# A change to a kernel

A Trainium2 kernel in raw Bass. Each change is traced through the code before it is run; then its result is given, and at the end why.

## The inputs

From the reference program:

~~~python
kernel_name = 'mk_adj_resnorm_d2_adj_r2_5184ae'
_drawn_inputs = setup_inputs
def setup_inputs(seed: int=0):
    np.random.seed(seed)
    _w = jnp.asarray
    def _rec_inputs():
        import jax
        import jax.numpy as jnp
        _gk = jax.random.key(seed)
        x = -0.0002928 + 1 * jax.random.normal(jax.random.fold_in(_gk, 1), (4096, 256), jnp.float32)
        _a = jax.random.bernoulli(jax.random.fold_in(_gk, 2), 0.000976562, (4096, 4096))
        adj = _a.astype(jnp.int32)
        return (x, adj)
    x, adj = _rec_inputs()
    def _L0_gnn_setup():
        import jax, jax.numpy as jnp
        import numpy as np
        N = 4096
        D_IN = 256
        D_OUT = 256
        key = jax.random.key(seed)
        k1, k2, k3, k4 = jax.random.split(key, 4)
        node_feats = jax.random.normal(k1, (N, D_IN), dtype=jnp.float32)
        adj_matrix = jax.random.randint(k2, (N, N), 0, 2, dtype=jnp.int32)
        w_self = jax.random.normal(k3, (D_OUT, D_IN), dtype=jnp.float32) * D_IN ** (-0.5)
        w_neigh = jax.random.normal(k4, (D_OUT, D_IN), dtype=jnp.float32) * D_IN ** (-0.5)
        return {'node_feats': node_feats, 'adj_matrix': adj_matrix, 'w_self': w_self, 'w_neigh': w_neigh}
    _L0_gnn_all = _L0_gnn_setup()
    _L0_gnn_in = {k: v for k, v in _L0_gnn_all.items() if k in ('w_self', 'w_neigh')}
    del _L0_gnn_all
    def _L1_gnn_setup():
        import jax, jax.numpy as jnp
        import numpy as np
        N, D_IN, D_OUT = (4096, 256, 256)
        key = jax.random.key(seed)
        ks = jax.random.split(key, 8)
        scale_in = 1.0 / np.sqrt(D_IN)
        scale_cat = 1.0 / np.sqrt(2 * D_OUT)
        return {'x': jax.random.normal(ks[0], (N, D_IN), dtype=jnp.float32), 'adj': jax.random.randint(ks[1], (N, N), 0, 2, dtype=jnp.int32), 'W_self': jax.random.uniform(ks[2], (D_IN, D_OUT), jnp.float32, -scale_in, scale_in), 'b_self': jax.random.uniform(ks[3], (D_OUT,), jnp.float32, -scale_in, scale_in), 'W_nb': jax.random.uniform(ks[4], (D_IN, D_OUT), jnp.float32, -scale_in, scale_in), 'b_nb': jax.random.uniform(ks[5], (D_OUT,), jnp.float32, -scale_in, scale_in), 'W_comb': jax.random.uniform(ks[6], (2 * D_OUT, D_OUT), jnp.float32, -scale_cat, scale_cat), 'b_comb': jax.random.uniform(ks[7], (D_OUT,), jnp.float32, -scale_cat, scale_cat)}
    _L1_gnn_all = _L1_gnn_setup()
    _L1_gnn_in = {k: v for k, v in _L1_gnn_all.items() if k in ('W_self', 'b_self', 'W_nb', 'b_nb', 'W_comb', 'b_comb')}
    del _L1_gnn_all
    return {'x': x, 'adj': adj, 'L0_gnn_w_self': _L0_gnn_in['w_self'], 'L0_gnn_w_neigh': _L0_gnn_in['w_neigh'], 'L1_gnn_W_self': _L1_gnn_in['W_self'], 'L1_gnn_b_self': _L1_gnn_in['b_self'], 'L1_gnn_W_nb': _L1_gnn_in['W_nb'], 'L1_gnn_b_nb': _L1_gnn_in['b_nb'], 'L1_gnn_W_comb': _L1_gnn_in['W_comb'], 'L1_gnn_b_comb': _L1_gnn_in['b_comb']}
def setup_inputs(seed=0):
    import zlib
    import numpy as np
    out = dict(_drawn_inputs(seed))
    spreads = {}
    factors = {'L1_gnn_b_self': 6.279, 'L1_gnn_b_nb': 5.302, 'L1_gnn_b_comb': 3.203}
    for name, (base, spread) in spreads.items():
        noise = np.random.default_rng([zlib.crc32(name.encode()), seed]).standard_normal(out[name].shape)
        drawn = base * np.exp(spread * noise) if base else spread * noise
        out[name] = jnp.asarray(drawn.astype(out[name].dtype))
    for name, factor in factors.items():
        out[name] = (out[name] * factor).astype(out[name].dtype)
    return out
~~~

## The kernel

This version passes the check below. Parts that the changes do not touch are left out, as marked.

~~~python
from contextlib import ExitStack
import concourse.bass as bass
from concourse import mybir
from concourse.alu_op_type import AluOpType as ALU
ACT = mybir.ActivationFunctionType
F32 = mybir.dt.float32
F16 = mybir.dt.float16
BF16 = mybir.dt.bfloat16
FP8 = mybir.dt.float8e4
AX = mybir.AxisListType
I32 = mybir.dt.int32
U8 = mybir.dt.uint8
P = 128
N = 4096
D = 256
DH = D // P
IW = 512
GROUPS = N // IW
TPG = IW // P
JT = N // P
CT = 2
CHUNKS = JT // CT
SLOTS = 4
MORE = 3
EARLY = 5
GD = TPG * D
TURN_BEHIND = {1: [2, 3], 2: [4], 3: [5], 4: [6], 5: [7], 8: [8], 9: [9]}
PRODUCT_BEHIND = {1: [2], 2: [3], 3: [4], 4: [5], 5: [6], 6: [7]}
FOLD_AT, MAXIMA_AT, BIAS_AT = 7, 10, 12
LATER = {0: (4, 5, 6), 1: (7,)}
AHEAD = 6
SPLIT_BEHIND = {0: (9, 12, 14), 1: (10, 13, 15), 2: (11, 14, 15), 3: (12, 15, 15), 4: (13, 15, 15), 5: (15, 15, 15),
                6: (15, 15, 15)}
FINAL_ORDER = [GROUPS - 1, 0] + list(range(GROUPS - 2, 0, -1))
RSQRT_SEED = float(0x5F1FFFF9)
RSQRT_GAIN, RSQRT_TERM = 0.703952253, 2.38924456
SCALE = 2.0 ** 11
Y_DOWN = 2.0 ** -16
EPS = 1e-5
SREP = 32
BN = 6
MANTISSA = 23
INV_STEPS = 11
def build(nc, adjT, xtile, xT, xcol, w0T, wnT, wsT, wbT, wc, bcol, bcomb, ident_d, comb_d, sel_d, out):
    with ExitStack() as ctx:
        def sb(name, shape, dt):
            return ctx.enter_context(nc.sbuf_tensor(name, shape, dt))
        def sem(name):
            return ctx.enter_context(nc.semaphore(name))
# ... lines 50 to 52 left out
        ROW32 = JT * IW // 4
        def quarter(g, q):
            return part32[:, g * ROW32 + q * GD:g * ROW32 + (q + 1) * GD]
        yhl = sb("yhl", [P, JT * 2 * D], F16)
# ... lines 57 to 62 left out
        spare = sb("spare", [P, GD], F32)
        x1T_hi = [sb("x1T_hi%d" % p, [P, 2 * D], F16) for p in range(2)]
        x1T_lo = [sb("x1T_lo%d" % p, [P, 2 * D], F16) for p in range(2)]
        x_turned = {g: quarter(4, g - EARLY) for g in range(EARLY, GROUPS)}
        x_in = [quarter(5, 3)] + [quarter(6, e) for e in range(4)] + [quarter(0, 1), quarter(4, 1), quarter(5, 1)]
        x1 = [spare[:, :], quarter(7, 2), quarter(0, 0), x0T[:, :], quarter(3, 1)] + x_in[EARLY:]
        own = [quarter(7, 3)] + [selfs[:, :]] * (GROUPS - 1)
# ... lines 70 to 72 left out
        w0 = sb("w0", [P, DH * D], F32)
# ... lines 74 to 78 left out
        wnsum = sb("wnsum", [P, D], F32)
        biasb = sb("biasb", [P, D], F32)
        ident = sb("ident", [P, P], F32)
        comb = sb("comb", [P, 2], F32)
        xs = sb("xs", [P, JT * SREP], BF16)
        xc = sb("xc", [P, JT], F32)
        srow = sb("srow", [P, IW], F32)
        sdeg = sb("sdeg", [P, 2 * TPG], F32)
        scol = sb("scol", [P, TPG], F32)
        dmax = sb("dmax", [P, TPG], F32)
        rdeg = sb("rdeg", [P, TPG], F32)
# ... lines 90 to 97 left out
        def in_raw(words):
            start, raw_at[0] = raw_at[0], raw_at[0] + words
            return raw[:, start:start + words]
# ... lines 101 to 106 left out
        def bank(name):
            return ctx.enter_context(nc.psum_tensor(name, [P, IW], F32))
        work = [bank("work0"), bank("work1")]
        acc0 = [bank("acc0_0"), bank("acc0_1")]
        L4, L5, T, Sb = bank("L4"), bank("L5"), bank("T"), bank("S")
        L0_BANK = {g: {5: acc0, 6: work}.get(g, [L4, L5]) for g in range(GROUPS)}
        L1_BANK = [L4, T, L5, L4]
        TP_BANK = [T, L5]
        END_BANKS = {GROUPS - 1: work, 0: acc0, 6: [L4, L5], 5: [T, Sb], 4: work, 3: acc0, 2: [L4, L5]}
        LAST_BANKS = [T, Sb, work[0], work[1]]
        def of_tile(banks, k):
            return banks[k // 2][:, (k % 2) * D:(k % 2 + 1) * D]
        names = """w0_in comb_in xc_in wn_in ident_in raw_in bcomb_in ones_set prep xs_ready
            turned xT_taken l0_ready l0_taken wprod_ready wprod_taken wmax_ready wsum_ready wscale_steps
            wscale_ready wparts_ready bcs_ready bias_steps biasb_ready mask_ready s_ready srow_ready comb_ready
            comb_taken scol_ready dmax_ready rdeg_ready nb_scale_ready pre_ready u_ready st_ready mv_ready
            inv_steps rstd_ready x1_ready tp_ready x1hi_ready x1lo_ready l1_ready yhi_ready ylo_ready l1_taken
            row_ready row0_ready own_ready own_moved fin_ready v_ready z_ready st2_ready mv2_ready
            rstd2_ready shift_ready act_out out_ready out_done""".split()
        S = {n: sem(n) for n in names}
        adj_in = [sem("adj%d" % k) for k in range(SLOTS + MORE)]
        xT_got = {g: sem("xT_got%d" % g) for g in range(EARLY, GROUPS)}
        x_got = [sem("x_got%d" % g) for g in range(GROUPS)]
        def slot_of(n):
            wide = EARLY * CHUNKS
            return n % (SLOTS + MORE) if n < wide else n % SLOTS
        def uses(n):
            return [m for m in range(n + 1) if slot_of(m) == slot_of(n)]
        block = ctx.enter_context(nc.Block())
        @block.sync
        def _(sp):
            def load(chunk, slot):
                sp.dma_start(stage[slot], adjT[chunk]).then_inc(adj_in[slot], 16)
            load(0, 0)
            sp.dma_start(x_in[0], xtile[0]).then_inc(x_got[0], 16)
            sp.dma_start(ident[:, :], ident_d).then_inc(S["ident_in"], 16)
            sp.dma_start(w0[:, :], w0T).then_inc(S["w0_in"], 16)
            for n in range(1, GROUPS * CHUNKS):
                if len(uses(n)) > 1:
                    sp.wait_ge(S["mask_ready"], uses(n)[-2] + 1)
                load(n, slot_of(n))
            for n, g in enumerate(FINAL_ORDER[:-1]):
                for h in range(2):
                    sp.wait_ge(S["act_out"], TPG * n + 2 * h + 2)
                    sp.dma_start(out[g][:, h * 2 * D:(h + 1) * 2 * D], x1_end[g][:, h * 2 * D:(h + 1) * 2 * D]
                                 ).then_inc(S["out_done"], 16)
            g = FINAL_ORDER[-1]
            for k in range(TPG):
                sp.wait_ge(S["out_ready"], k + 1)
                sp.dma_start(out[g][:, k * D:(k + 1) * D], x1_end[g][:, k * D:(k + 1) * D]
                             ).then_inc(S["out_done"], 16)
            sp.wait_ge(S["out_done"], 16 * (2 * (GROUPS - 1) + TPG))
        @block.gpsimd
        def _(pool):
            pool.dma_start(xc[:, :], xcol).then_inc(S["xc_in"], 16)
            pool.dma_start(x_in[1], xtile[1]).then_inc(x_got[1], 16)
            pool.dma_start(wn_r, wnT).then_inc(S["wn_in"], 16)
            pool.dma_start(x_in[2], xtile[2]).then_inc(x_got[2], 16)
            pool.dma_start(comb[:, :], comb_d).then_inc(S["comb_in"], 16)
            pool.dma_start(x_in[3], xtile[3]).then_inc(x_got[3], 16)
            for dst, src in ((ws_r, wsT), (wb_r, wbT), (wc_r, wc), (bc_r, bcol)):
                pool.dma_start(dst, src).then_inc(S["raw_in"], 16)
            pool.dma_start(biasb[:, :], bcomb[0:1, :].broadcast_to((P, D))).then_inc(S["bcomb_in"], 16)
            pool.dma_start(x_in[4], xtile[4]).then_inc(x_got[4], 16)
            for g in range(EARLY, GROUPS):
                pool.dma_start(x_turned[g], xT[g]).then_inc(xT_got[g], 16)
            pool.wait_ge(S["row0_ready"], 4)
            pool.dma_start(x_in[5], xtile[5]).then_inc(x_got[5], 16)
            pool.wait_ge(S["row_ready"], 4)
            pool.dma_start(x_in[6], xtile[6]).then_inc(x_got[6], 16)
            pool.wait_ge(S["row_ready"], 5)
            pool.dma_start(x_in[7], xtile[7]).then_inc(x_got[7], 16)
            pool.wait_ge(S["l1_taken"], TPG)
            nc.gpsimd.tensor_copy(own_end[0], own[0]).then_inc(S["own_moved"], 1)
            pool.wait_ge(S["row0_ready"], 6)
            pool.wait_ge(S["tp_ready"], 4)
            nc.gpsimd.tensor_copy(x1_end[1], x1[1]).then_inc(S["own_moved"], 1)
        @block.scalar
        def _(act):
            def convert(g, c):
                n = g * CHUNKS + c
                act.wait_ge(adj_in[slot_of(n)], 16 * len(uses(n)))
                o = (g * JT + c * CT) * IW
                nc.scalar.activation(mask8[:, o:o + CT * IW], stage[slot_of(n)], ACT.Sign, saturate=False
                                     ).then_inc(S["mask_ready"], 1)
            def x1_high(g):
                for p in range(2):
                    act.wait_ge(S["tp_ready"], 2 * g + p + 1)
                    nc.scalar.copy(x1T_hi[p][:, :], TP_BANK[p][:, :]).then_inc(S["x1hi_ready"], 1)
            def y_high(g, tiles):
                for k in tiles:
                    t = g * TPG + k
                    act.wait_ge(S["l1_ready"], t + 1)
                    nc.scalar.activation(yhl[:, 2 * t * D:2 * t * D + D], L1_BANK[k][:, D:2 * D], ACT.Copy,
                                         scale=Y_DOWN).then_inc(S["yhi_ready"], 1)
            for g in range(GROUPS):
                if g == EARLY - 1:
                    act.wait_ge(S["l0_ready"], 2 * GROUPS)
                if g == GROUPS - 3:
                    act.wait_ge(S["x1_ready"], TPG)
                if g == GROUPS - 2:
                    act.wait_ge(S["x1_ready"], TPG * EARLY)
                if g == GROUPS - 1:
                    act.wait_ge(S["biasb_ready"], 1)
                    act.wait_ge(S["wparts_ready"], 4)
                for c in range(CHUNKS):
                    if g == GROUPS - 1 and c == CHUNKS // 2:
                        act.wait_ge(S["own_moved"], 2)
                    convert(g, c)
                    if g >= 1:
                        split, first, last = SPLIT_BEHIND[g - 1]
                        if c == split:
                            x1_high(g - 1)
                        if c == first:
                            y_high(g - 1, (0, 1))
                        if c == last:
                            y_high(g - 1, (2, 3))
            x1_high(GROUPS - 1)
            y_high(GROUPS - 1, range(TPG))
            for n, g in enumerate(FINAL_ORDER[:-1]):
                act.wait_ge(S["shift_ready"], n + 1)
                for k in range(TPG):
                    z = x1_end[g][:, k * D:(k + 1) * D]
                    nc.scalar.activation(z, z, ACT.Identity, bias=shift[n % 2][:, k:k + 1],
                                         scale=rstd2[n % 2][:, k:k + 1]).then_inc(S["act_out"], 1)
        @block.vector
        def _(dve):
# ... lines 234 to 238 left out
            nc.vector.tensor_copy(xsv[:, 0, :], xc[:, :]).then_inc(S["prep"], 1)
            dve.wait_ge(S["prep"], 2)
            nc.vector.tensor_tensor(xc[:, :], xc[:, :], xsv[:, 0, :], ALU.subtract).then_inc(S["prep"], 1)
            dve.wait_ge(S["prep"], 3)
            nc.vector.tensor_copy(xsv[:, 1, :], xc[:, :]).then_inc(S["prep"], 1)
            dve.wait_ge(S["prep"], 4)
            nc.vector.tensor_tensor(xc[:, :], xc[:, :], xsv[:, 1, :], ALU.subtract).then_inc(S["prep"], 1)
            dve.wait_ge(S["prep"], 5)
            nc.vector.tensor_copy(xsv[:, 2, :], xc[:, :]).then_inc(S["xs_ready"], 1)
            nc.vector.memset(xsv[:, 3, :], 1.0).then_inc(S["xs_ready"], 1)
            def take_xT(n):
                dve.wait_ge(S["turned"], n + 1)
                if n >= 2:
                    dve.wait_ge(S["l0_ready"], n - 1)
                half = n % 2
                nc.vector.tensor_copy(x0T[:, :].rearrange("p (h i) -> p h i", h=DH)[:, :, half * D:(half + 1) * D],
                                      work[half][:, :].rearrange("p (h i) -> p h i", h=DH)
                                      ).then_inc(S["xT_taken"], 1)
            def take_l0(g, half):
                dve.wait_ge(S["l0_ready"], 2 * g + half + 1)
                nc.vector.tensor_copy(l0_32[:, g * GD + half * 2 * D:g * GD + (half + 1) * 2 * D],
                                      L0_BANK[g][half][:, :]).then_inc(S["l0_taken"], 1)
            def degrees(g):
                dve.wait_ge(S["s_ready"], g + 1)
                for k in range(TPG):
                    nc.vector.tensor_copy(srow[:, k * P:(k + 1) * P], Sb[:, k * P:(k + 1) * P]
                                          ).then_inc(S["srow_ready"], 1)
                dve.wait_ge(S["comb_ready"], g + 1)
                nc.vector.tensor_copy(sdeg[:, :], L1_BANK[1][:, 0:2 * TPG]).then_inc(S["comb_taken"], 1)
                dve.wait_ge(S["comb_taken"], g + 1)
                sv = sdeg[:, :].rearrange("p (k c) -> p c k", c=2)
                nc.vector.scalar_tensor_tensor(out=scol[:, :], in0=sv[:, 1, :], scalar=0.0, in1=sv[:, 0, :],
                                               op0=ALU.is_gt, op1=ALU.mult).then_inc(S["scol_ready"], 1)
            def neighbour_scale(g):
                sv = sdeg[:, :].rearrange("p (k c) -> p c k", c=2)
                nc.vector.tensor_scalar(dmax[:, :], sv[:, 1, :], 1.0, None, ALU.max).then_inc(S["dmax_ready"], 1)
                dve.wait_ge(S["dmax_ready"], g + 1)
                nc.vector.reciprocal(rdeg[:, :], dmax[:, :]).then_inc(S["rdeg_ready"], 1)
                dve.wait_ge(S["rdeg_ready"], g + 1)
                nc.vector.tensor_scalar(nb_scale[:, g * TPG:(g + 1) * TPG], rdeg[:, :], wunscale[:, 1:2], 1 / Y_DOWN,
                                        ALU.mult, ALU.mult).then_inc(S["nb_scale_ready"], 1)
            inv_calls = [0]
            def inv_std(var, scale, width, gain, eps, done):
# ... lines 282 to 284 left out
                ve_, sd_, r0_, r1_, rt_ = (b[:, 0:width] for b in (ve, sd, r0, r1, rt))
                nc.vector.tensor_scalar(ve_, var, eps, None, ALU.add).then_inc(steps, 1)
                dve.wait_ge(steps, at + 1)
                nc.vector.tensor_scalar(r0_.bitcast(I32), ve_.bitcast(I32), -0.5, RSQRT_SEED,
                                        ALU.mult, ALU.add).then_inc(steps, 1)
                nc.vector.tensor_scalar(sd_, ve_, -0.5, None, ALU.mult).then_inc(steps, 1)
                for m, (r, scaled, factor) in enumerate(((r0_, r1_, 2 * RSQRT_GAIN), (r1_, scale, 1.5 * gain))):
                    at_m = at + 3 + 4 * m
# ... lines 293 to 306 left out
            def chain(g):
                degrees(g)
                x = x_in[g]
                dve.wait_ge(S["scol_ready"], g + 1)
                dve.wait_ge(S["l0_taken"], 2 * g + 2)
                for k in range(TPG):
                    pre = l0_32[:, g * GD + k * D:g * GD + (k + 1) * D]
                    nc.vector.scalar_tensor_tensor(out=pre, in0=wnsum[:, :], scalar=scol[:, k:k + 1], in1=pre,
                                                   op0=ALU.mult, op1=ALU.add).then_inc(S["pre_ready"], 1)
                dve.wait_ge(x_got[g], 16)
                for k in range(TPG):
                    dve.wait_ge(S["pre_ready"], g * TPG + k + 1)
                    nc.vector.scalar_tensor_tensor(out=x[:, k * D:(k + 1) * D],
                                                   in0=l0_32[:, g * GD + k * D:g * GD + (k + 1) * D], scalar=0.0,
                                                   in1=x[:, k * D:(k + 1) * D], op0=ALU.max, op1=ALU.add
                                                   ).then_inc(S["u_ready"], 1)
                for k in range(TPG):
                    dve.wait_ge(S["u_ready"], g * TPG + k + 1)
                    nc.vector.bn_stats(stats[:, k * BN:(k + 1) * BN], x[:, k * D:(k + 1) * D]).then_inc(S["st_ready"], 1)
                for k in range(TPG):
                    dve.wait_ge(S["st_ready"], g * TPG + k + 1)
                    nc.vector.bn_aggr(mv[:, 2 * k:2 * k + 2], stats[:, k * BN:(k + 1) * BN]).then_inc(S["mv_ready"], 1)
                dve.wait_ge(S["mv_ready"], (g + 1) * TPG)
                inv_std(mv[:, :].rearrange("p (k c) -> p c k", c=2)[:, 1, :], rstd[:, :], TPG, SCALE, EPS,
                        S["rstd_ready"])
                dve.wait_ge(S["rstd_ready"], g + 1)
                if g == 2:
                    dve.wait_ge(S["row0_ready"], 2)
                elif g == 3:
                    dve.wait_ge(S["l0_ready"], 2 * EARLY)
                elif g == 4:
                    dve.wait_ge(S["row_ready"], 3)
                for k in range(TPG):
                    nc.vector.tensor_scalar(x1[g][:, k * D:(k + 1) * D], x[:, k * D:(k + 1) * D],
                                            mv[:, 2 * k:2 * k + 1], rstd[:, k:k + 1], ALU.subtract, ALU.mult
                                            ).then_inc(S["x1_ready"], 1)
            def split_x1(g):
                for p in range(2):
                    dve.wait_ge(S["x1hi_ready"], 2 * g + p + 1)
                    nc.vector.tensor_tensor(x1T_lo[p][:, :], TP_BANK[p][:, :], x1T_hi[p][:, :], ALU.subtract
                                            ).then_inc(S["x1lo_ready"], 1)
            def take_l1(g):
                for k in range(TPG):
                    t = g * TPG + k
                    dve.wait_ge(S["yhi_ready"], t + 1)
                    nc.vector.scalar_tensor_tensor(out=yhl[:, (2 * t + 1) * D:(2 * t + 2) * D],
                                                   in0=L1_BANK[k][:, D:2 * D], scalar=Y_DOWN,
                                                   in1=yhl[:, 2 * t * D:(2 * t + 1) * D],
                                                   op0=ALU.mult, op1=ALU.subtract).then_inc(S["ylo_ready"], 1)
                    nc.vector.scalar_tensor_tensor(out=own[g][:, k * D:(k + 1) * D], in0=L1_BANK[k][:, 0:D],
                                                   scalar=wunscale[:, 0:1], in1=biasb[:, :],
                                                   op0=ALU.mult, op1=ALU.add).then_inc(S["l1_taken"], 1)
            def close_row(g):
                dve.wait_ge(S["row_ready"], g)
                dve.wait_ge(S["l1_taken"], (g + 1) * TPG)
                dve.wait_ge(S["nb_scale_ready"], g + 1)
                for k in range(TPG):
                    nc.vector.scalar_tensor_tensor(out=own_end[g][:, k * D:(k + 1) * D], in0=of_tile(work, k),
                                                   scalar=nb_scale[:, g * TPG + k:g * TPG + k + 1],
                                                   in1=own[g][:, k * D:(k + 1) * D], op0=ALU.mult, op1=ALU.add
                                                   ).then_inc(S["own_ready"], 1)
# ... lines 368 to 370 left out
            take_l0(0, 1)
            dve.wait_ge(S["wprod_ready"], 1)
            nc.vector.tensor_copy(wnsum[:, :], acc0[0][:, 0:D]).then_inc(S["wprod_taken"], 1)
            for e in range(1, 4):
                take_xT(2 * e)
                take_xT(2 * e + 1)
                take_l0(e, 0)
                take_l0(e, 1)
            dve.wait_ge(S["raw_in"], 64)
            dve.wait_ge(S["ones_set"], 1)
            for m in range(2 * DH):
                nc.vector.tensor_scalar(bcs[:, m * P:(m + 1) * P], ones_r, bc_r[:, 3 * m:3 * m + 1], None, ALU.mult
                                        ).then_inc(S["bcs_ready"], 1)
            dve.wait_ge(S["wprod_ready"], 2)
            nc.vector.tensor_copy(wself, acc0[0][:, :]).then_inc(S["wprod_taken"], 1)
            dve.wait_ge(S["wprod_ready"], 3)
            nc.vector.tensor_copy(wnb, acc0[1][:, :]).then_inc(S["wprod_taken"], 1)
            dve.wait_ge(S["wprod_taken"], 3)
            for c, w in enumerate((wself, wnb)):
                nc.vector.tensor_reduce(wmax[:, c:c + 1], w, AX.X, ALU.max,
                                        apply_absolute_value=True).then_inc(S["wmax_ready"], 1)
            take_xT(8)
            take_xT(9)
            dve.wait_ge(S["wsum_ready"], 1)
            nc.vector.tensor_scalar(wmax[:, :], acc0[0][:, 0:2], 2.0 ** -100, None, ALU.max
                                    ).then_inc(S["wscale_steps"], 1)
# ... lines 397 to 403 left out
            nc.vector.tensor_scalar(wunscale[:, :].bitcast(I32), wexp[:, :], 2.0 ** MANTISSA,
                                    -14 * 2.0 ** MANTISSA, ALU.mult, ALU.add).then_inc(S["wscale_steps"], 1)
            dve.wait_ge(S["wscale_ready"], 1)
            def side(w, c):
                return w[:, :].rearrange("p (h c o) -> p h c o", h=DH, c=2)[:, :, c, :]
            def plain(w):
                return w.rearrange("p (h o) -> p h o", h=DH)
            for c, w in enumerate((wself, wnb)):
                nc.vector.tensor_scalar(side(w_hi, c), plain(w), wscale[:, c:c + 1], None, ALU.mult
                                        ).then_inc(S["wparts_ready"], 1)
            dve.wait_ge(S["wparts_ready"], 2)
            for c, w in enumerate((wself, wnb)):
                nc.vector.scalar_tensor_tensor(out=side(w_lo, c), in0=plain(w), scalar=wscale[:, c:c + 1],
                                               in1=side(w_hi, c), op0=ALU.mult, op1=ALU.subtract
                                               ).then_inc(S["wparts_ready"], 1)
            dve.wait_ge(S["wprod_ready"], 4)
            dve.wait_ge(S["bcomb_in"], 16)
            nc.vector.tensor_tensor(biasb[:, :], acc0[1][:, 0:D], biasb[:, :], ALU.add).then_inc(S["bias_steps"], 1)
            dve.wait_ge(S["bias_steps"], 1)
            nc.vector.tensor_scalar(biasb[:, :], biasb[:, :], SCALE, None, ALU.mult).then_inc(S["biasb_ready"], 1)
            dve.wait_ge(S["biasb_ready"], 1)
            dve.wait_ge(S["wscale_steps"], 3)
            for g in range(GROUPS):
                chain(g)
                for n in LATER.get(g, ())[:1]:
                    take_l0(n, 0)
                    take_l0(n, 1)
                split_x1(g)
                take_l1(g)
                for n in LATER.get(g, ())[1:]:
                    take_l0(n, 0)
                    take_l0(n, 1)
                neighbour_scale(g)
                if 1 <= g < GROUPS - 1:
                    close_row(g)
# ... lines 439 to 477 left out
            def moments_of(a, b):
                m = mv[:, 2 * a:2 * b].rearrange("p (k c) -> p c k", c=2)
                return m[:, 0, :], m[:, 1, :]
# ... lines 481 to 501 left out
        def _(pe):
            mm = nc.tensor.matmul
            def turn_x(n):
                g, half = n // 2, n % 2
                if n == 0:
                    pe.wait_ge(S["ident_in"], 16)
                if half == 0:
                    pe.wait_ge(x_got[g], 16)
                if n >= 2:
                    pe.wait_ge(S["xT_taken"], n - 1)
                for h in range(DH):
                    for k in range(2):
                        o = (2 * half + k) * D + h * P
                        last = nc.tensor.transpose(work[half][:, (2 * h + k) * P:(2 * h + k + 1) * P],
                                                   x_in[g][:, o:o + P], ident[:, :])
                last.then_inc(S["turned"], 1)
            def layer0_products(n):
                g, half = n // 2, n % 2
                if n == 0:
                    pe.wait_ge(S["w0_in"], 16)
                if g < EARLY:
                    pe.wait_ge(S["xT_taken"], n + 1)
                elif half == 0:
                    pe.wait_ge(xT_got[g], 16)
                if g == 5:
                    pe.wait_ge(S["biasb_ready"], 1)
                elif g == 6:
                    pe.wait_ge(S["xT_taken"], 2 * EARLY)
                elif g == 7:
                    pe.wait_ge(S["l1_taken"], TPG)
                elif n >= 2:
                    pe.wait_ge(S["l0_taken"], n - 1)
                for k in range(2):
                    for h in range(DH):
                        o = h * IW + (2 * half + k) * P
                        last = mm(L0_BANK[g][half][:, k * D:(k + 1) * D], x_turned.get(g, x0T)[:, o:o + P],
                                  w0[:, h * D:(h + 1) * D], start=(h == 0), stop=(h == DH - 1))
                last.then_inc(S["l0_ready"], 1)
            def row_sums():
                pe.wait_ge(S["ones_set"], 1)
                pe.wait_ge(S["wn_in"], 16)
                for m in range(DH):
                    last = mm(acc0[0][:, 0:D], ones_r, wn_r[:, m * D:(m + 1) * D], start=(m == 0), stop=(m == DH - 1))
                last.then_inc(S["wprod_ready"], 1)
            def fold(dst, lhs, rhs0):
                for h in range(DH):
                    for m in range(DH):
                        last = mm(dst[:, h * D:(h + 1) * D], lhs[:, m * D + h * P:m * D + (h + 1) * P],
                                  wc_r[:, (rhs0 + m) * D:(rhs0 + m + 1) * D], start=(m == 0), stop=(m == DH - 1))
                last.then_inc(S["wprod_ready"], 1)
            def fold_weights():
                pe.wait_ge(S["raw_in"], 64)
                pe.wait_ge(S["wprod_taken"], 1)
                fold(acc0[0], ws_r, 0)
                fold(acc0[1], wb_r, DH)
            def sum_maxima():
                pe.wait_ge(S["wmax_ready"], 2)
                mm(acc0[0][:, 0:2], ones_r, wmax[:, :], start=True, stop=True).then_inc(S["wsum_ready"], 1)
            def fold_bias():
                pe.wait_ge(S["bcs_ready"], 2 * DH)
                pe.wait_ge(S["wprod_taken"], 3)
                for m in range(2 * DH):
                    last = mm(acc0[1][:, 0:D], bcs[:, m * P:(m + 1) * P], wc_r[:, m * D:(m + 1) * D],
                              start=(m == 0), stop=(m == 2 * DH - 1))
                last.then_inc(S["wprod_ready"], 1)
            def neighbour_sums(g, first, end):
                if g == 0 and first == 0:
                    pe.wait_ge(S["xs_ready"], 2)
                elif first == 0:
                    pe.wait_ge(S["comb_taken"], g)
                for j in range(first, end):
                    if j % CT == 0:
                        pe.wait_ge(S["mask_ready"], g * CHUNKS + j // CT + 1)
                    q = j % 4 * SREP
                    last = mm(Sb[q:q + SREP, :], xs[:, j * SREP:(j + 1) * SREP],
                              mask8[:, (g * JT + j) * IW:(g * JT + j + 1) * IW],
                              start=(j < 4), stop=(j >= JT - 4), tile_position=(0, q))
                if end == JT:
                    last.then_inc(S["s_ready"], 1)
            def columns(g):
                if g == 0:
                    pe.wait_ge(S["comb_in"], 16)
                for k in range(TPG):
                    pe.wait_ge(S["srow_ready"], g * TPG + k + 1)
                    last = mm(L1_BANK[1][:, 2 * k:2 * k + 2], srow[:, k * P:(k + 1) * P], comb[:, :], start=True, stop=True)
                last.then_inc(S["comb_ready"], 1)
            def aggregate(dst, g, k, j, clear, stop):
                o = (g * JT + j) * IW + k * P
                for part in range(2):
                    last = mm(dst, mask8[:, o:o + P], yhl[:, (2 * j + part) * D:(2 * j + part + 1) * D],
                              start=(clear and part == 0), stop=(stop and part == 1), skip_group_check=True)
                return last
            def aggregate_row(banks, g, j, first, stop):
                for k in range(TPG):
                    last = aggregate(of_tile(banks, k), g, k, j, first and k % 2 == 0, stop)
                return last
            def y_of(j):
                pe.wait_ge(S["yhi_ready"], j + 1)
                pe.wait_ge(S["ylo_ready"], j + 1)
            def row_0(g, tiles):
                for k in tiles:
                    j = g * TPG + k
                    if j == 0:
                        pe.wait_ge(S["l0_taken"], 2 * 5 + 2)
                    y_of(j)
                    last = aggregate_row(acc0, 0, j, j == 0, j == JT - 1)
                    if k == TPG - 1:
                        last.then_inc(S["row0_ready"], 1)
            def turn_x1(g):
                for p in range(2):
                    pe.wait_ge(S["x1_ready"], g * TPG + 2 * p + 2)
                    if p == 0 and g >= 1:
                        pe.wait_ge(S["l1_taken"], TPG * g)
                    if p == 1 and g in LATER:
                        pe.wait_ge(S["l0_taken"], 2 * LATER[g][0] + 2)
                    for k in range(2):
                        for h in range(DH):
                            o = (2 * p + k) * D + h * P
                            last = nc.tensor.transpose(TP_BANK[p][:, (2 * k + h) * P:(2 * k + h + 1) * P],
                                                       x1[g][:, o:o + P], ident[:, :])
                    last.then_inc(S["tp_ready"], 1)
# ... lines 623 to 638 left out
            layer0_products(0)
            layer0_products(1)
            row_sums()
            for c in range(CHUNKS):
                neighbour_sums(0, c * CT, (c + 1) * CT)
                for n in TURN_BEHIND.get(c, ()):
                    turn_x(n)
                for n in PRODUCT_BEHIND.get(c, ()):
                    layer0_products(n)
                if c == FOLD_AT:
                    fold_weights()
                if c == MAXIMA_AT:
                    sum_maxima()
                if c == BIAS_AT:
                    fold_bias()
            for g in range(GROUPS):
                if g >= 1:
                    neighbour_sums(g, AHEAD * CT, JT)
                    row_0(g - 1, (0,))
                columns(g)
                if g >= 1:
                    row_0(g - 1, (1, 2, 3))
                for n in LATER.get(g, ()):
                    layer0_products(2 * n)
                    layer0_products(2 * n + 1)
                if g == 1:
                    pe.wait_ge(S["l0_taken"], 2 * 6 + 2)
                elif g >= 2:
                    pe.wait_ge(S["own_ready"], TPG * (g - 1))
                lower = TPG * g
                kept = lower - 2 if g >= 1 else 0
                for j in range(kept):
                    aggregate_row(work, g, j, j == 0, False)
                if g + 1 < GROUPS:
                    neighbour_sums(g + 1, 0, AHEAD * CT)
                turn_x1(g)
                for j in range(kept, lower):
                    aggregate_row(work, g, j, j == 0, False)
                for k in range(TPG):
                    layer1_products(g, k)
# ... lines 679 to 684 left out
            for n, g in enumerate(FINAL_ORDER):
                first = TPG * (g + 1)
                if 2 <= n < GROUPS - 1:
                    if n == 2:
                        pe.wait_ge(S["l1_taken"], JT)
                    elif n == 3:
                        pe.wait_ge(S["comb_taken"], GROUPS)
                    elif n >= 4:
                        pe.wait_ge(S["v_ready"], TPG * (n - 3))
# ... lines 694 to 706 left out
def kernel(**inputs):
# ... lines 708 to 715 left out
    comb = _np.zeros((P, 2), _np.float32)
# ... lines 717 to 722 left out
        "xtile": x.reshape(GROUPS, TPG, P, D).transpose(0, 2, 1, 3).reshape(GROUPS, P, TPG * D),
# ... lines 724 to 738 left out
    args = [nc.dram_tensor(k, v.shape, _mybir.dt.from_np(v.dtype), kind="ExternalInput").ap()
            for k, v in arrays.items()]
    out = nc.dram_tensor("out_dram", (GROUPS, P, TPG * D), F32, kind="ExternalOutput").ap()
# ... lines 742 to 745 left out
~~~

## The check

Each version is built for the chip and then run in the instruction-level simulator with its race detector on. The run must end, and the outputs must be finite and agree with the reference within bounds. A version can fail by a data race, a semaphore race, a deadlock, NaN or inf, wrong values, a read of memory that it has not written, or a refusal by the build. The simulator fills memory that was never written with NaN and refuses most reads of bytes that still belong to an earlier tile.

## Change 1, to the kernel above

~~~diff
--- before.py
+++ after.py
@@ -24,11 +24,8 @@
 MORE = 3
 EARLY = 5
 GD = TPG * D
-TURN_BEHIND = {1: [2, 3], 2: [4], 3: [5], 4: [6], 5: [7], 8: [8], 9: [9]}
-PRODUCT_BEHIND = {1: [2], 2: [3], 3: [4], 4: [5], 5: [6], 6: [7]}
-FOLD_AT, MAXIMA_AT, BIAS_AT = 7, 10, 12
-LATER = {0: (4, 5, 6), 1: (7,)}
-AHEAD = 6
+TURNED = 2
+AHEAD = {1: 6, 2: 6, 3: 6}
 SPLIT_BEHIND = {0: (9, 12, 14), 1: (10, 13, 15), 2: (11, 14, 15), 3: (12, 15, 15), 4: (13, 15, 15), 5: (15, 15, 15),
                 6: (15, 15, 15)}
 FINAL_ORDER = [GROUPS - 1, 0] + list(range(GROUPS - 2, 0, -1))
@@ -63,7 +60,7 @@
         spare = sb("spare", [P, GD], F32)
         x1T_hi = [sb("x1T_hi%d" % p, [P, 2 * D], F16) for p in range(2)]
         x1T_lo = [sb("x1T_lo%d" % p, [P, 2 * D], F16) for p in range(2)]
-        x_turned = {g: quarter(4, g - EARLY) for g in range(EARLY, GROUPS)}
+        x_turned = {g: quarter(3 if g < EARLY else 4, g - (TURNED if g < EARLY else EARLY)) for g in range(TURNED, GROUPS)}
         x_in = [quarter(5, 3)] + [quarter(6, e) for e in range(4)] + [quarter(0, 1), quarter(4, 1), quarter(5, 1)]
         x1 = [spare[:, :], quarter(7, 2), quarter(0, 0), x0T[:, :], quarter(3, 1)] + x_in[EARLY:]
         own = [quarter(7, 3)] + [selfs[:, :]] * (GROUPS - 1)
@@ -79,11 +76,11 @@
         wnsum = sb("wnsum", [P, D], F32)
         biasb = sb("biasb", [P, D], F32)
         ident = sb("ident", [P, P], F32)
-        comb = sb("comb", [P, 2], F32)
         xs = sb("xs", [P, JT * SREP], BF16)
         xc = sb("xc", [P, JT], F32)
         srow = sb("srow", [P, IW], F32)
-        sdeg = sb("sdeg", [P, 2 * TPG], F32)
+        sparts = sb("sparts", [P, 4 * TPG], F32)
+        ssum = sb("ssum", [P, TPG], F32)
         scol = sb("scol", [P, TPG], F32)
         dmax = sb("dmax", [P, TPG], F32)
         rdeg = sb("rdeg", [P, TPG], F32)
@@ -109,23 +106,23 @@
         work = [bank("work0"), bank("work1")]
         acc0 = [bank("acc0_0"), bank("acc0_1")]
         L4, L5, T, Sb = bank("L4"), bank("L5"), bank("T"), bank("S")
-        L0_BANK = {g: {5: acc0, 6: work}.get(g, [L4, L5]) for g in range(GROUPS)}
+        L0_BANK = {g: work if g == 6 else [L4, L5] for g in range(GROUPS)}
         L1_BANK = [L4, T, L5, L4]
         TP_BANK = [T, L5]
         END_BANKS = {GROUPS - 1: work, 0: acc0, 6: [L4, L5], 5: [T, Sb], 4: work, 3: acc0, 2: [L4, L5]}
         LAST_BANKS = [T, Sb, work[0], work[1]]
         def of_tile(banks, k):
             return banks[k // 2][:, (k % 2) * D:(k % 2 + 1) * D]
-        names = """w0_in comb_in xc_in wn_in ident_in raw_in bcomb_in ones_set prep xs_ready
+        names = """w0_in xc_in wn_in ident_in raw_in bcomb_in ones_set prep xs_ready
             turned xT_taken l0_ready l0_taken wprod_ready wprod_taken wmax_ready wsum_ready wscale_steps
             wscale_ready wparts_ready bcs_ready bias_steps biasb_ready mask_ready s_ready srow_ready comb_ready
-            comb_taken scol_ready dmax_ready rdeg_ready nb_scale_ready pre_ready u_ready st_ready mv_ready
+            comb_taken ssum_ready scol_ready dmax_ready rdeg_ready nb_scale_ready pre_ready u_ready st_ready mv_ready
             inv_steps rstd_ready x1_ready tp_ready x1hi_ready x1lo_ready l1_ready yhi_ready ylo_ready l1_taken
             row_ready row0_ready own_ready own_moved fin_ready v_ready z_ready st2_ready mv2_ready
             rstd2_ready shift_ready act_out out_ready out_done""".split()
         S = {n: sem(n) for n in names}
         adj_in = [sem("adj%d" % k) for k in range(SLOTS + MORE)]
-        xT_got = {g: sem("xT_got%d" % g) for g in range(EARLY, GROUPS)}
+        xT_got = {g: sem("xT_got%d" % g) for g in range(TURNED, GROUPS)}
         x_got = [sem("x_got%d" % g) for g in range(GROUPS)]
         def slot_of(n):
             wide = EARLY * CHUNKS
@@ -137,10 +134,10 @@
         def _(sp):
             def load(chunk, slot):
                 sp.dma_start(stage[slot], adjT[chunk]).then_inc(adj_in[slot], 16)
+            sp.dma_start(ident[:, :], ident_d).then_inc(S["ident_in"], 16)
+            sp.dma_start(x_in[0], xtile[0]).then_inc(x_got[0], 16)
+            sp.dma_start(w0[:, :], w0T).then_inc(S["w0_in"], 16)
             load(0, 0)
-            sp.dma_start(x_in[0], xtile[0]).then_inc(x_got[0], 16)
-            sp.dma_start(ident[:, :], ident_d).then_inc(S["ident_in"], 16)
-            sp.dma_start(w0[:, :], w0T).then_inc(S["w0_in"], 16)
             for n in range(1, GROUPS * CHUNKS):
                 if len(uses(n)) > 1:
                     sp.wait_ge(S["mask_ready"], uses(n)[-2] + 1)
@@ -161,15 +158,16 @@
             pool.dma_start(xc[:, :], xcol).then_inc(S["xc_in"], 16)
             pool.dma_start(x_in[1], xtile[1]).then_inc(x_got[1], 16)
             pool.dma_start(wn_r, wnT).then_inc(S["wn_in"], 16)
-            pool.dma_start(x_in[2], xtile[2]).then_inc(x_got[2], 16)
-            pool.dma_start(comb[:, :], comb_d).then_inc(S["comb_in"], 16)
-            pool.dma_start(x_in[3], xtile[3]).then_inc(x_got[3], 16)
+            for g in (2, 3):
+                pool.dma_start(x_turned[g], xT[g]).then_inc(xT_got[g], 16)
             for dst, src in ((ws_r, wsT), (wb_r, wbT), (wc_r, wc), (bc_r, bcol)):
                 pool.dma_start(dst, src).then_inc(S["raw_in"], 16)
             pool.dma_start(biasb[:, :], bcomb[0:1, :].broadcast_to((P, D))).then_inc(S["bcomb_in"], 16)
-            pool.dma_start(x_in[4], xtile[4]).then_inc(x_got[4], 16)
-            for g in range(EARLY, GROUPS):
+            for g in range(4, GROUPS):
                 pool.dma_start(x_turned[g], xT[g]).then_inc(xT_got[g], 16)
+            for g in range(TURNED, EARLY):
+                pool.wait_ge(S["mask_ready"], (g - 1) * CHUNKS + CHUNKS + 2)
+                pool.dma_start(x_in[g], xtile[g]).then_inc(x_got[g], 16)
             pool.wait_ge(S["row0_ready"], 4)
             pool.dma_start(x_in[5], xtile[5]).then_inc(x_got[5], 16)
             pool.wait_ge(S["row_ready"], 4)
@@ -200,7 +198,9 @@
                     nc.scalar.activation(yhl[:, 2 * t * D:2 * t * D + D], L1_BANK[k][:, D:2 * D], ACT.Copy,
                                          scale=Y_DOWN).then_inc(S["yhi_ready"], 1)
             for g in range(GROUPS):
-                if g == EARLY - 1:
+                if g == 3:
+                    act.wait_ge(S["l0_ready"], 2 * EARLY)
+                if g == 4:
                     act.wait_ge(S["l0_ready"], 2 * GROUPS)
                 if g == GROUPS - 3:
                     act.wait_ge(S["x1_ready"], TPG)
@@ -264,14 +264,18 @@
                     nc.vector.tensor_copy(srow[:, k * P:(k + 1) * P], Sb[:, k * P:(k + 1) * P]
                                           ).then_inc(S["srow_ready"], 1)
                 dve.wait_ge(S["comb_ready"], g + 1)
-                nc.vector.tensor_copy(sdeg[:, :], L1_BANK[1][:, 0:2 * TPG]).then_inc(S["comb_taken"], 1)
+                turned = T[:, :].rearrange("p (k q r) -> p k r q", q=4, r=SREP)[:, :, 0:TPG, :]
+                nc.vector.tensor_reduce(sparts[:, :].rearrange("p (k r) -> p k r", r=TPG), turned, AX.X, ALU.add
+                                        ).then_inc(S["comb_taken"], 1)
                 dve.wait_ge(S["comb_taken"], g + 1)
-                sv = sdeg[:, :].rearrange("p (k c) -> p c k", c=2)
-                nc.vector.scalar_tensor_tensor(out=scol[:, :], in0=sv[:, 1, :], scalar=0.0, in1=sv[:, 0, :],
+                parts = sparts[:, :].rearrange("p (k r) -> p k r", r=TPG)
+                nc.vector.tensor_reduce(ssum[:, :], parts[:, :, 0:3], AX.X, ALU.add).then_inc(S["ssum_ready"], 1)
+                dve.wait_ge(S["ssum_ready"], g + 1)
+                nc.vector.scalar_tensor_tensor(out=scol[:, :], in0=parts[:, :, 3], scalar=0.0, in1=ssum[:, :],
                                                op0=ALU.is_gt, op1=ALU.mult).then_inc(S["scol_ready"], 1)
             def neighbour_scale(g):
-                sv = sdeg[:, :].rearrange("p (k c) -> p c k", c=2)
-                nc.vector.tensor_scalar(dmax[:, :], sv[:, 1, :], 1.0, None, ALU.max).then_inc(S["dmax_ready"], 1)
+                degree = sparts[:, :].rearrange("p (k r) -> p k r", r=TPG)[:, :, 3]
+                nc.vector.tensor_scalar(dmax[:, :], degree, 1.0, None, ALU.max).then_inc(S["dmax_ready"], 1)
                 dve.wait_ge(S["dmax_ready"], g + 1)
                 nc.vector.reciprocal(rdeg[:, :], dmax[:, :]).then_inc(S["rdeg_ready"], 1)
                 dve.wait_ge(S["rdeg_ready"], g + 1)
@@ -333,7 +337,7 @@
                 if g == 2:
                     dve.wait_ge(S["row0_ready"], 2)
                 elif g == 3:
-                    dve.wait_ge(S["l0_ready"], 2 * EARLY)
+                    dve.wait_ge(S["l0_ready"], 2 * TURNED)
                 elif g == 4:
                     dve.wait_ge(S["row_ready"], 3)
                 for k in range(TPG):
@@ -371,9 +375,9 @@
             take_l0(0, 1)
             dve.wait_ge(S["wprod_ready"], 1)
             nc.vector.tensor_copy(wnsum[:, :], acc0[0][:, 0:D]).then_inc(S["wprod_taken"], 1)
+            take_xT(2)
+            take_xT(3)
             for e in range(1, 4):
-                take_xT(2 * e)
-                take_xT(2 * e + 1)
                 take_l0(e, 0)
                 take_l0(e, 1)
             dve.wait_ge(S["raw_in"], 64)
@@ -389,8 +393,6 @@
             for c, w in enumerate((wself, wnb)):
                 nc.vector.tensor_reduce(wmax[:, c:c + 1], w, AX.X, ALU.max,
                                         apply_absolute_value=True).then_inc(S["wmax_ready"], 1)
-            take_xT(8)
-            take_xT(9)
             dve.wait_ge(S["wsum_ready"], 1)
             nc.vector.tensor_scalar(wmax[:, :], acc0[0][:, 0:2], 2.0 ** -100, None, ALU.max
                                     ).then_inc(S["wscale_steps"], 1)
@@ -411,11 +413,13 @@
             for c, w in enumerate((wself, wnb)):
                 nc.vector.tensor_scalar(side(w_hi, c), plain(w), wscale[:, c:c + 1], None, ALU.mult
                                         ).then_inc(S["wparts_ready"], 1)
+            take_l0(4, 0)
             dve.wait_ge(S["wparts_ready"], 2)
             for c, w in enumerate((wself, wnb)):
                 nc.vector.scalar_tensor_tensor(out=side(w_lo, c), in0=plain(w), scalar=wscale[:, c:c + 1],
                                                in1=side(w_hi, c), op0=ALU.mult, op1=ALU.subtract
                                                ).then_inc(S["wparts_ready"], 1)
+            take_l0(4, 1)
             dve.wait_ge(S["wprod_ready"], 4)
             dve.wait_ge(S["bcomb_in"], 16)
             nc.vector.tensor_tensor(biasb[:, :], acc0[1][:, 0:D], biasb[:, :], ALU.add).then_inc(S["bias_steps"], 1)
@@ -425,14 +429,17 @@
             dve.wait_ge(S["wscale_steps"], 3)
             for g in range(GROUPS):
                 chain(g)
-                for n in LATER.get(g, ())[:1]:
-                    take_l0(n, 0)
-                    take_l0(n, 1)
+                if g == 0:
+                    take_l0(5, 0)
+                    take_l0(5, 1)
+                elif g == 1:
+                    take_l0(7, 0)
+                    take_l0(7, 1)
                 split_x1(g)
                 take_l1(g)
-                for n in LATER.get(g, ())[1:]:
-                    take_l0(n, 0)
-                    take_l0(n, 1)
+                if g == 0:
+                    take_l0(6, 0)
+                    take_l0(6, 1)
                 neighbour_scale(g)
                 if 1 <= g < GROUPS - 1:
                     close_row(g)
@@ -519,14 +526,12 @@
                 g, half = n // 2, n % 2
                 if n == 0:
                     pe.wait_ge(S["w0_in"], 16)
-                if g < EARLY:
+                if g < TURNED:
                     pe.wait_ge(S["xT_taken"], n + 1)
                 elif half == 0:
                     pe.wait_ge(xT_got[g], 16)
-                if g == 5:
-                    pe.wait_ge(S["biasb_ready"], 1)
-                elif g == 6:
-                    pe.wait_ge(S["xT_taken"], 2 * EARLY)
+                if g == 6:
+                    pe.wait_ge(S["xT_taken"], 2 * TURNED)
                 elif g == 7:
                     pe.wait_ge(S["l1_taken"], TPG)
                 elif n >= 2:
@@ -579,11 +584,9 @@
                 if end == JT:
                     last.then_inc(S["s_ready"], 1)
             def columns(g):
-                if g == 0:
-                    pe.wait_ge(S["comb_in"], 16)
                 for k in range(TPG):
                     pe.wait_ge(S["srow_ready"], g * TPG + k + 1)
-                    last = mm(L1_BANK[1][:, 2 * k:2 * k + 2], srow[:, k * P:(k + 1) * P], comb[:, :], start=True, stop=True)
+                    last = nc.tensor.transpose(T[:, k * P:(k + 1) * P], srow[:, k * P:(k + 1) * P], ident[:, :])
                 last.then_inc(S["comb_ready"], 1)
             def aggregate(dst, g, k, j, clear, stop):
                 o = (g * JT + j) * IW + k * P
@@ -601,8 +604,6 @@
             def row_0(g, tiles):
                 for k in tiles:
                     j = g * TPG + k
-                    if j == 0:
-                        pe.wait_ge(S["l0_taken"], 2 * 5 + 2)
                     y_of(j)
                     last = aggregate_row(acc0, 0, j, j == 0, j == JT - 1)
                     if k == TPG - 1:
@@ -612,8 +613,8 @@
                     pe.wait_ge(S["x1_ready"], g * TPG + 2 * p + 2)
                     if p == 0 and g >= 1:
                         pe.wait_ge(S["l1_taken"], TPG * g)
-                    if p == 1 and g in LATER:
-                        pe.wait_ge(S["l0_taken"], 2 * LATER[g][0] + 2)
+                    if p == 1 and g < 2:
+                        pe.wait_ge(S["l0_taken"], 12 if g == 0 else 16)
                     for k in range(2):
                         for h in range(DH):
                             o = (2 * p + k) * D + h * P
@@ -639,39 +640,50 @@
             layer0_products(0)
             layer0_products(1)
             row_sums()
-            for c in range(CHUNKS):
-                neighbour_sums(0, c * CT, (c + 1) * CT)
-                for n in TURN_BEHIND.get(c, ()):
-                    turn_x(n)
-                for n in PRODUCT_BEHIND.get(c, ()):
-                    layer0_products(n)
-                if c == FOLD_AT:
-                    fold_weights()
-                if c == MAXIMA_AT:
-                    sum_maxima()
-                if c == BIAS_AT:
-                    fold_bias()
+            neighbour_sums(0, 0, 4)
+            turn_x(2)
+            turn_x(3)
+            layer0_products(2)
+            layer0_products(3)
+            neighbour_sums(0, 4, 10)
+            for n in range(4, 8):
+                layer0_products(n)
+            neighbour_sums(0, 10, 16)
+            fold_weights()
+            neighbour_sums(0, 16, 20)
+            sum_maxima()
+            layer0_products(8)
+            layer0_products(9)
+            neighbour_sums(0, 20, 26)
+            fold_bias()
+            neighbour_sums(0, 26, JT)
             for g in range(GROUPS):
                 if g >= 1:
-                    neighbour_sums(g, AHEAD * CT, JT)
+                    neighbour_sums(g, AHEAD.get(g, 0) * CT, JT)
+                if g == 1:
+                    layer0_products(14)
+                elif g >= 2:
                     row_0(g - 1, (0,))
                 columns(g)
-                if g >= 1:
+                if g == 0:
+                    for n in range(10, 13):
+                        layer0_products(n)
+                elif g == 1:
+                    row_0(0, range(TPG))
+                    layer0_products(15)
+                    pe.wait_ge(S["l0_taken"], 14)
+                else:
                     row_0(g - 1, (1, 2, 3))
-                for n in LATER.get(g, ()):
-                    layer0_products(2 * n)
-                    layer0_products(2 * n + 1)
-                if g == 1:
-                    pe.wait_ge(S["l0_taken"], 2 * 6 + 2)
-                elif g >= 2:
                     pe.wait_ge(S["own_ready"], TPG * (g - 1))
                 lower = TPG * g
                 kept = lower - 2 if g >= 1 else 0
                 for j in range(kept):
                     aggregate_row(work, g, j, j == 0, False)
-                if g + 1 < GROUPS:
-                    neighbour_sums(g + 1, 0, AHEAD * CT)
+                if g + 1 in AHEAD:
+                    neighbour_sums(g + 1, 0, AHEAD[g + 1] * CT)
                 turn_x1(g)
+                if g == 0:
+                    layer0_products(13)
                 for j in range(kept, lower):
                     aggregate_row(work, g, j, j == 0, False)
                 for k in range(TPG):
~~~

### Trace

1. The hunks, in order.
 - Constants: the schedule tables go; `TURNED = 2`; `AHEAD` becomes a dict for rows 1..3.
 - `x_turned` now covers g=2..7: `quarter(3,0..2)` for 2..4, `quarter(4,0..2)` for 5..7.
 - `comb` and `sdeg` are replaced by `sparts` (64 B) and `ssum` (16 B).
 - `L0_BANK[5]` moves from acc0 to L4/L5. `comb_in` goes, `ssum_ready` comes, `xT_got` starts at 2.
 - sync: first loads reordered. gpsimd: xT[2..4] loaded early, x_in[2..4] later, behind `mask_ready`.
 - scalar: new `l0_ready` wait at g=3.
 - vector: degrees through two `tensor_reduce`; fewer `take_xT`; group 4 taken among the weight steps; groups 5, 6, 7 taken in rows 0 and 1.
 - PE: waits of `layer0_products`, `columns` as transposes, `row_0` and `turn_x1` waits, and the main order.

2. Row 3 of the mask as a home for x_turned. Could `convert(3, c)` overwrite `quarter(3,0..2)` while products 4..9 read it? ACT does `act.wait_ge(S["l0_ready"], 2 * EARLY)` = 10 before row 3. PE increments in order 0..9, so 10 means that products 8 and 9 are complete. Row 4 still waits for 16, which covers products 10..15. x1[4] = `quarter(3,1)` waits for `row_ready` 3, long after. The extra stage slots are partly unseen; `wide = EARLY * CHUNKS` = 80 keeps them in use through row 4, and the change does not touch that count.

3. x_in loads. g=2 waits mask_ready 1*16+18 = 34, g=3 waits 50, g=4 waits 66. chain(2) needs s_ready 3, hence 48 masks; chain(3) needs 64; chain(4) needs 80. Each threshold is met without its chain. PE no longer reads x_in[2..4] before x1. Overwriting by mask row 6 waits for x1_ready 20, after chain(4). Pool's later waits (row0_ready 4, row_ready 4 and 5) stay after these in program order, and none is needed by masks up to 66. Closed.

4. x0T. take_xT(2) waits l0_ready 1 and take_xT(3) waits 2, so each half is free. Products 2 and 3 wait xT_taken 3 and 4. chain(3) writes x1[3] = x0T after l0_ready 4: products 0..3 are its only readers now, since `x_turned.get(g, x0T)` finds g≥2. Closed by that lookup.

5. Layer-0 banks. Takes on DVE run 0..7, 8, 9, 10, 11, 12, 13, 14, 15 in n order.
 - Product 4 waits l0_taken 3, so take 2 emptied L4. Product 8 waits 7 and 9 waits 8. Product 10 waits 9 (take 8 out of L4) and 11 waits 10.
 - Product 12 writes work[0] after xT_taken 4, the last turn copy; 13 writes work[1] on the same basis.
 - Product 14 writes L4 after l1_taken 4, when layer1 of row 0 has been read; 15 does the same for L5.
 - Row 1 aggregates into work after `pe.wait_ge(S["l0_taken"], 14)`.
 - turn_x1(0), p=1, writes L5 after l0_taken 12; turn_x1(1) after 16. The 12 also frees L4 for layer1.
 The layer1 waits themselves are partly left out.

6. acc0 lost its l0_taken 12 wait in `row_0`. Is anyone still reading it? Products 10 and 11 no longer use it. Its last DVE readers are the wmax and biasb operations, before ylo_ready of row 0; `y_of(0)` waits for ylo_ready 1. ScalarE and VectorE queues are strict FIFO by the Trainium skill (PSUM Partial Sum Buffer), and biasb has `bias_steps` and `biasb_ready` waits besides. Closed.

7. Startup deadlock? PE issues turns 2 and 3, products 2..7, fold_weights, sum_maxima, products 8 and 9, fold_bias. DVE takes 1.0..3.1, builds bcs, copies wself and wnb (wprod_ready 2, 3), makes wmax (sum_maxima needs 2), waits wsum_ready, then take 8 between w_hi and w_lo, take 9, and wprod_ready 4. Product 8 needs l0_taken 7, already given. Both orders meet.

8. Rows 0 and 1. PE: columns(0), products 10..12, neighbour_sums(1,0,12), turn_x1(0), product 13, layer1. DVE: chain(0), takes 10 and 11, split, take_l1, takes 12 and 13. Product 13 precedes layer1, so take 13 is met. Row 1: product 14 waits l1_taken 4; columns(1) needs srow_ready 8, reached after take 13; row_0(0); product 15; wait 14. DVE after chain(1) takes 14 and 15; turn_x1(1) follows. Neighbour sums ahead need masks 22, 38, 54 (c=5), while ACT blocks in `x1_high` no earlier than c=9, 10, 11. No cycle.

9. Later rows. From row 4, `AHEAD.get(g,0)` is 0, so `neighbour_sums(g,0,JT)` begins at j=0 with comb_taken g and start for j<4. PE at g=4 needs 80 masks. ACT blocks at c=12 on x1_high(3), whose transposes PE issued at g=3 needing no row 4 mask. At row 7, c=8, own_moved 2 needs row0_ready 6, from row_0(5) in PE's g=6, which needs no row 7 mask. Closed.

10. Degrees. The transpose gives T[p, k*128+i] = srow[i, k*128+p], the same orientation as srow^T @ comb. `"p (k q r) -> p k r q"` with q=4, r=32 and k=4 has shape [128,4,32,4]; the slice leaves [128,4,4,4]; reducing X sums the four quadrants, with steps 128, 1, 32. r=3 is the ones row, r=0..2 the three bf16 parts, which ssum adds. The comb contents are left out; the names xsv 0..3 and the old columns (sum, degree) match this. Sb's 128 rows are all written, 32 per quadrant. Everything is fp32 and VectorE may read PSUM. Two SBUF inputs of scol start at partition 0.

11. Hazards of sparts and ssum. RAW: comb_taken g+1 and ssum_ready g+1 are waited. WAR: scol_ready and dmax_ready are waited before the next chain. T: comb_taken is on the reduce that reads T, and turn_x1 writes T only after x1_ready. At columns(1), DVE has finished take_l1(0), so bank T is free through srow_ready. Several transposes in one bank are harmless because none accumulates.

12. PE's ident was waited for in `turn_x(0)` by `ident_in`, before columns. xT[2..4] are indexed as xT[5..7] were; the array's shape is in the left-out kernel. SBUF grows by about 40 B net; the total cannot be formed fully. Whether bcs shares bytes with l0_32 group 4, now written earlier, is in left-out lines and not guessed.

13. Nothing printed fails. The riskiest access is the use of `quarter(3,0..2)` under mask row 3, closed by ACT's `l0_ready` 10 wait; next is acc0, closed by `y_of(0)`. The forecast is that the version passes, with residual doubt on unseen aliases and space.

Verdict before the run: it passes the check (chance of passing: 82 in 100).

### Result

The version passed the check.

## Why change 1 passed

A near version deadlocked:

~~~text
DeadlockException: Deadlock detected!
simulate(): machine quiescent with 53 timeline(s) still parked — deadlock:
  core 0 I-115: parked on SemWait { wait: SyncWait { sync_type: semaphore, id: 123, ant_name: Some("mask_ready"), wait_mode: sem_ge_imm, wait_value: Some(27), wait_reg: None }, receive_overhead_ns: 0 }
  core 0 I-2340: parked on SemWait { wait: SyncWait { sync_type: semaphore, id: 112, ant_name: Some("l0_taken"), wait_mode: sem_ge_imm, wait_value: Some(12), wait_reg: None }, receive_overhead_ns: 29 }
[cut]
~~~

From that version to this one:

~~~diff
--- before.py
+++ after.py
@@ -420,4 +420,5 @@
                                                in1=side(w_hi, c), op0=ALU.mult, op1=ALU.subtract
                                                ).then_inc(S["wparts_ready"], 1)
+            take_l0(4, 1)
             dve.wait_ge(S["wprod_ready"], 4)
             dve.wait_ge(S["bcomb_in"], 16)
~~~

The tightest place is the count in `turn_x1(0)`: for p=1, `pe.wait_ge(S["l0_taken"], 12 if g == 0 else 16)`. PE must get past it before DVE can finish `split_x1(0)`. The rule comes from the code: each `take_l0` adds one to `l0_taken`, so 12 needs twelve takes ahead of `split_x1(0)`. The passing version has exactly twelve: eight for groups 0 to 3, `take_l0(4, 0)`, `take_l0(4, 1)`, and both halves of group 5 after `chain(0)`.

The near version lacks `take_l0(4, 1)`. Product 10 waits for 9 and runs, product 11 waits for 10 and runs, and the count ends at 11. The next take, `take_l0(6, 0)`, stands behind `split_x1(0)`, which waits for `x1hi_ready` 2. That needs ACT's second copy, hence `tp_ready` 2, hence the PE transposes held at 12. The message shows this wait: `l0_taken`, value 12. ACT would stop in `x1_high(0)` after converting c=9 of row 1, at `mask_ready` 26, which fits the other printed wait, for 27, in the sync queue's loads. That the 27 belongs to that queue is likely; the message names no engine. The same cycle of waits would hang a chip; no chip run is shown.

The trace in hindsight. The forecast was right. Steps 5, 7 and 8 decided it: the takes listed in order, both halves of group 4 among the weight steps, and 12 reached before `split_x1`. Recounted: load thresholds 34, 50, 66; masks ahead 22, 38, 54; growth 64+16-8-32 = 40 bytes. The `comb` contents in step 10, the layer-1 waits in step 5, the aliases and the xT array shape in step 12 rested on left-out lines. So did the claim that `ident_in` is waited for first, since the call `turn_x(0)` is not printed. The pass settles these doubts for the simulator only.

To carry over. When takes behind a shared counting semaphore are moved or split, count the increments that precede each consumer's wait in the producer's program order, and check that none of the needed ones stands behind work which that waiting engine must feed and feeds only after that wait.
